# A change to a kernel

A Trainium2 kernel in raw Bass. Each change is traced through the code before it is run; then its result is given, and at the end why.

## The inputs

From the reference program:

~~~python
kernel_name = 'mk_prb_d1_jaxref_r4_1e84d6'
_drawn_inputs = setup_inputs
def setup_inputs(seed: int=0):
    np.random.seed(seed)
    _w = jnp.asarray
    def _L0_attn_setup():
        import jax, jax.numpy as jnp
        import numpy as np
        N_HEADS = 16
        HEAD_DIM = 64
        ROPE_THETA = 10000.0
        EPS = 1e-06
        def _rmsnorm(x, w):
            rms = jnp.sqrt(jnp.mean(jnp.square(x), axis=-1, keepdims=True) + EPS)
            return x / rms * w
        def _rope(x, cos, sin):
            x1, x2 = jnp.split(x, 2, axis=-1)
            return jnp.concatenate([x1 * cos - x2 * sin, x1 * sin + x2 * cos], axis=-1)
        key = jax.random.key(seed)
        ks = jax.random.split(key, 3)
        B, T, C = (2, 512, 256)
        x = jax.random.normal(ks[0], (B, T, C), dtype=jnp.float32)
        wqkv = jax.random.normal(ks[1], (3 * N_HEADS * HEAD_DIM, C), dtype=jnp.float32) * C ** (-0.5)
        wo = jax.random.normal(ks[2], (C, N_HEADS * HEAD_DIM), dtype=jnp.float32) * (N_HEADS * HEAD_DIM) ** (-0.5)
        q_norm_w = jnp.ones((HEAD_DIM,), dtype=jnp.float32)
        k_norm_w = jnp.ones((HEAD_DIM,), dtype=jnp.float32)
        return {'x': x, 'wqkv': wqkv, 'wo': wo, 'q_norm_w': q_norm_w, 'k_norm_w': k_norm_w}
    _L0_attn_in = _L0_attn_setup()
    def _L0_ffn_setup():
        import jax, jax.numpy as jnp
        import numpy as np
        B, S, H, E = (2, 2048, 256, 8)
        SCALE = 0.5
        key = jax.random.key(seed)
        k1, k2 = jax.random.split(key)
        x = jax.random.normal(k1, (B, S, H), dtype=jnp.float32)
        gate_w = jax.random.normal(k2, (E, H), dtype=jnp.float32) * 0.02
        coeff = SCALE * (1.0 + 0.05 * jnp.arange(E, dtype=jnp.float32))
        expert_w = coeff[:, None, None] * jnp.eye(H, dtype=jnp.float32)
        return {'x': x, 'gate_w': gate_w, 'expert_w': expert_w}
    _L0_ffn_in = _L0_ffn_setup()
    _d = {'L0_attn_x': _L0_attn_in['x'], 'L0_attn_wqkv': _L0_attn_in['wqkv'], 'L0_attn_wo': _L0_attn_in['wo'], 'L0_attn_q_norm_w': _L0_attn_in['q_norm_w'], 'L0_attn_k_norm_w': _L0_attn_in['k_norm_w'], 'L0_ffn_gate_w': _L0_ffn_in['gate_w'], 'L0_ffn_expert_w': _L0_ffn_in['expert_w']}
    _x0 = _d['L0_attn_x']
    _d['L0_attn_x'] = jax.random.normal(jax.random.fold_in(jax.random.key(seed), 1), (16, 512, 256), dtype=_x0.dtype)
    del _x0
    return _d
def setup_inputs(seed=0):
    import zlib
    import numpy as np
    out = dict(_drawn_inputs(seed))
    spreads = {'L0_attn_q_norm_w': (1.0, 0.6), 'L0_attn_k_norm_w': (1.0, 0.6)}
    factors = {}
    for name, (base, spread) in spreads.items():
        noise = np.random.default_rng([zlib.crc32(name.encode()), seed]).standard_normal(out[name].shape)
        drawn = base * np.exp(spread * noise) if base else spread * noise
        out[name] = jnp.asarray(drawn.astype(out[name].dtype))
    for name, factor in factors.items():
        out[name] = (out[name] * factor).astype(out[name].dtype)
    return out
~~~

## The kernel

This version passes the check below. Parts that the changes do not touch are left out, as marked.

~~~python
from contextlib import ExitStack
from functools import lru_cache
import numpy as np
import concourse.bass as bass
from concourse import mybir
from concourse.alu_op_type import AluOpType as ALU
ACT = mybir.ActivationFunctionType
AX = mybir.AxisListType
F32 = mybir.dt.float32
F32R = mybir.dt.float32r
BF16 = mybir.dt.bfloat16
U32 = mybir.dt.uint32
I32 = mybir.dt.int32
P = 128
HEADS = 16
D = 64
HEADS_OF_PAIR = 2
PAIRS = HEADS // HEADS_OF_PAIR
SCALE = D ** -0.5
RMS_EPS = 1e-6
LN_EPS = 1e-5
MASKED = -1e30
TERMS = ((0, 0), (0, 1), (1, 0))
ITEMS = (1, 3, 2, 0)
BANKS = 4
GROUP = 2
DEPTH = 3
LAST = (1, 1, 1, 2, 2, 2, 3, 3, 3, 4, 4, 4, 5, 5, 5)
STATS_PAIR = 3
NORM_PAIR = 4
XT_PAIR = 6
START_PAIR = 1
CHOOSE_PAIR = 7
# ... lines 34 to 39 left out
def block_program(nc, x, wqkv_t, wo_t, norm_w, rope_cos, rope_sin, expert_t, out):
    B, T, C = x.shape
    NT = T // P
    NC = C // P
    E = expert_t.shape[2]
    PW = 2 * D
    U = B * PAIRS
    G = B // GROUP
    GT = GROUP * NT
    NS = GT + E - 1
# ... lines 50 to 52 left out
    with ExitStack() as ctx:
        def sb(name, shape, dt=F32):
            return ctx.enter_context(nc.sbuf_tensor(name, shape, dt))
        def sem(name):
            return ctx.enter_context(nc.semaphore(name))
# ... lines 58 to 62 left out
        ident = sb("ident", [P, P])
# ... lines 64 to 72 left out
        before = sb("before", [P, E, E])
# ... lines 74 to 103 left out
        y_rows_s = sb("y_rows_s", [P, 2, C])
# ... lines 105 to 108 left out
        qk_rot = sb("qk_rot", [P, NT, 2 * PW])
# ... lines 110 to 121 left out
        w_dram = nc.dram_tensor("w_dram", [E, P, 2, NC, C], F32).ap()
        x_dram = [nc.dram_tensor(f"x_dram{n}", [NS * P, C], F32).ap() for n in range(2)]
        y_dram = [nc.dram_tensor(f"y_dram{n}", [NS * P, C], F32).ap() for n in range(2)]
        ps_s = [ctx.enter_context(nc.psum_tensor(f"ps_s{i}", [P, 2, 512], F32)) for i in range(2)]
        ps_g = [ctx.enter_context(nc.psum_tensor(f"ps_g{i}", [P, 512], F32)) for i in range(BANKS)]
# ... lines 127 to 135 left out
        s_w_free = sem("s_w_free")
# ... lines 137 to 151 left out
        s_qk_t = sem("s_qk_t")
        s_qk_hi = sem("s_qk_hi")
        s_qk_lo = sem("s_qk_lo")
# ... lines 155 to 186 left out
        s_ys = sem("s_ys")
# ... lines 188 to 196 left out
        def live(u):
            return 0 <= u < U
        def pair_of(u):
            return u % PAIRS
        def batch_of(u):
            return u // PAIRS
        def gate_cols(u):
            return E if pair_of(u) == 0 else 0
        def tile(t):
            return slice(t * P, (t + 1) * P)
        def width(k):
            return (ITEMS[k] + 1) * P
        def turns_x(u):
            return pair_of(u) == XT_PAIR and 0 <= batch_of(u) and batch_of(u) + 1 < B
        def ranks_in(u):
            return batch_of(u) // GROUP if live(u) and u % (GROUP * PAIRS) == PAIRS - 1 else None
        def slots_in(u):
            if u >= U - PAIRS:
                return ranks_in(u - 1)
            return ranks_in(u - 2)
        @lru_cache(None)
        def sorted_tiles(u):
            found = []
            for g in range(G):
                for s in range(NS):
                    if u == (U - 6 + LAST[s] if g == G - 1 else min(U - 6, g * GROUP * PAIRS + 13 + s)):
                        found.append(g * NS + s)
            return tuple(found)
        def tiles_now(u):
            return sorted_tiles(u) if u >= U - 6 else ()
        def tiles_before(u):
            return sorted_tiles(u - 1) if u - 1 < U - 6 else ()
        def back_in(u):
# ... lines 230 to 234 left out
        def added_in(u):
            for b in range(B):
                g, half = divmod(b, GROUP)
                last = U + 1 + half if g == G - 1 else min(U, g * GROUP * PAIRS + (31 if g < G - 2 else 29) + 3 * half)
                if u == last:
                    return b, (0, 1) if last >= U else (1,)
                if u == last - 1 and last < U:
                    return b, (0,)
            return None
        def projection(u):
            if not 3 <= u < U + 3:
                return None
            return divmod(u - 3, 2)
# ... lines 248 to 251 left out
        def pt_parts(k):
            return ((0, 2),) if narrow(k) else ((0, 1), (1, 2))
        def pt_count(u, k, part):
            return len(pt_parts(k)) * u + part + 1
        @lru_cache(None)
        def uses(u):
            found = []
            now = tiles_now(u)
            if live(u):
                found += ["s"]
            found += [f"ex{i}" for i in tiles_before(u)]
            if live(u - 1):
                found += ["pt3.0"]
            found += [f"xs{i}" for i in sorted_tiles(u)[0:2]]
            if turns_x(u):
                found += ["xt0", "xt1", "o", "qkv0"]
            else:
                found += ["o"] * live(u - 1) + ["qkv0"] * live(u + 2)
            found += [f"ex{i}" for i in now[0:1]] + [f"xs{i}" for i in now[2:3]]
            if live(u + 2):
                found += ["qkv1"]
            if live(u):
                found += ["pt1.0"]
            if projection(u):
                found += ["proj"]
            if ranks_in(u) is not None:
                found += ["rank"]
            found += [f"ex{i}" for i in now[1:3]]
            if live(u):
                found += ["pt0.0", "pt1.1"]
            if live(u + 1):
                found += ["kt", "qt"]
            if live(u + 2):
                found += ["qkv2", "qkv3"]
            if live(u):
                found += ["pt2.0", "pt2.1"]
            return tuple(found)
        @lru_cache(None)
        def uses_until(u):
            return NC if u < -1 else uses_until(u - 1) + len(uses(u - 1))
        def g_bank(u, use):
            return (uses_until(u) + uses(u).index(use)) % BANKS
        def qkv_bank(u, t):
            return g_bank(u - 2, f"qkv{t}")
        def qk_bank(u, n):
            return g_bank(u - 1, ("kt", "qt")[n])
        def pt_bank(u, k, part):
            return g_bank(u + 1 if k == 3 else u, f"pt{k}.{part}")
        def score_ps(u, k):
            if k == 0:
                return ps_g[g_bank(u, "s")][:, :].rearrange("p (h w) -> p h w", h=HEADS_OF_PAIR)
# ... lines 303 to 308 left out
        def scatters(u):
            for n in range(3):
                g = slots_in(u - 1 - n)
                if g is not None and g < G - 1:
                    return g, range(3 * n, min(3 * n + 3, GT))
            for n in range(3):
                g = slots_in(u - n)
                if g == G - 1:
                    return g, range(3 * n, min(3 * n + 3, GT))
            return None
        def gathers(u):
# ... lines 320 to 331 left out
        def loads(i, of=2):
            return 16 * (i // of + 1)
        STAGES = (0, 1, 2, 4, 6, PAIRS)
# ... lines 335 to 337 left out
        def weight_chunks():
            stop = [E * (p > 0) + p * 3 * PW for p in STAGES]
            one, two = stop[1], 3 * PW
            places = ((0, 0), (0, one), (0, 2 * one), (0, 2 * one + two), (1, 0), (1, 2 * two),
                      (2, 0), (3, 0), (4, 0), (2, 0))
            for n, (to, at) in enumerate(places):
                c, first, last = n % NC, stop[n // NC], stop[n // NC + 1]
                yield w_qkv[:, :, c, first:last], wqkv_t[:, c, first:last], staged[to][:, at:at + last - first]
# ... lines 346 to 417 left out
        def _(pool):
# ... lines 419 to 454 left out
            def row_deviations(b):
                pool.wait_ge(s_var_pool, b + 1)
                pool.tensor_tensor(ln_rstd[:, :], ln_ve[:, :], neg_half[:, 0, :], ALU.pow).then_inc(s_rstd_dve, 1)
# ... lines 458 to 490 left out
            def split_weights(n):
                pool.wait_ge(s_split_hi, n + 1)
                pool.tensor_tensor(w_out[:, 1, n, :], wo_raw[:, n, :], w_out[:, 0, n, :].bitcast(F32), ALU.subtract)\
                    .then_inc(s_wo_split, 1)
                pool.tensor_tensor(w_tile[:, n % 2, 1, :, :], we_raw[:, n % 2, :, :], w_tile[:, n % 2, 0, :, :].bitcast(F32),
                                   ALU.subtract).then_inc(s_we_split, 1)
            def find_tiles(g):
                def own(r):
                    r.then_inc(s_pool_self, 1)
                    pool.wait_ge(s_pool_self, seen(s_pool_self))
                pool.wait_ge(s_passed, g + 1)
                for n in (4, 2, 1):
                    own(pool.tensor_tensor(passed[:, :, 0:n], passed[:, :, 0:n], passed[:, :, n:2 * n], ALU.add))
                own(pool.tensor_scalar(tile_expert[:, :], passed[:, :, 0], float(E - 1), None, ALU.min))
                pool.tensor_copy(tile_expert_i[:, g % 2, :], tile_expert[:, :]).then_inc(s_tiles, 1)
            def start_rows(b, half):
# ... lines 507 to 511 left out
                if b == 1 and half == 0:
                    pool.wait_ge(s_w_free, 10)
                pool.tensor_tensor(acc[:, b % 4, rows, :], xin[:, rows, :], xn[:, b % GROUP, rows, :], ALU.add)\
                    .then_inc(s_x_free, 1)
            def unit(u):
# ... lines 517 to 523 left out
                    gather_rows(b, ts)
                if live(u):
                    pool.wait_ge(s_scaled_prob[1], u + 1)
                if live(u) and pair_of(u) == STATS_PAIR and batch_of(u) + 1 < B:
                    row_deviations(batch_of(u) + 1)
                if 0 <= u < E:
                    split_weights(u)
                if live(u) and pair_of(u) in (0, START_PAIR):
                    start_rows(batch_of(u), pair_of(u))
                found = ranks_in(u - 3) if u >= U - PAIRS else ranks_in(u - 2)
                if found is not None:
                    find_tiles(found)
                if live(u + 2):
                    if live(u + 1):
                        pool.wait_ge(s_qk_t, 2 * (u + 2))
                    rotate(u + 2, 0)
                    rotate(u + 2, 1)
# ... lines 541 to 555 left out
        def _(act):
            def take_xt(b):
                for c in range(NC):
                    act.wait_ge(s_xt, NC * b + c + 1)
                    act.activation(xn_t[:, 0, c, :], ps_g[xt_bank(b, c)][:, :], ACT.Copy).then_inc(s_xt_hi, 1)
            def take_qkv(u, t):
                gate = gate_cols(u)
                ps = ps_g[qkv_bank(u, t)][:, gate:]
                n = NT * u + t
                act.wait_ge(s_qkv, n + 1)
                if n >= 2:
                    act.wait_ge(s_sums, n - 1)
                act.activation(qk_sq[:, t % 2, :, 0:D], ps[:, 0:2 * PW].rearrange("p (n d) -> p n d", d=D), ACT.Square)
                if gate:
                    act.activation(scores_g[:, t, :], ps_g[qkv_bank(u, t)][:, 0:E], ACT.Copy).then_inc(s_gate, 1)
                if u >= 3:
                    act.wait_ge(s_o, u - 2)
                act.activation(v[:, u % 3, t, :], ps[:, 2 * PW:3 * PW], ACT.Copy).then_inc(s_v, 1)
            def take_qk(u, n):
                act.wait_ge(s_qk_t, 2 * u + n + 1)
                act.activation((k_t, q_t)[n][:, 0, :], ps_g[qk_bank(u, n)][:, :], ACT.Copy).then_inc(s_qk_hi, 1)
# ... lines 577 to 589 left out
            def take_pt(u, k, part):
                i, w = ITEMS[k], width(k)
                h0, h1 = pt_parts(k)[part]
                act.wait_ge(s_pt[k], pt_count(u, k, part))
                act.activation(prob_t[:, h0:h1, 0:i + 1, tile(i)],
                               ps_g[pt_bank(u, k, part)][:, 0:(h1 - h0) * w].rearrange("p (h j q) -> p h j q", h=h1 - h0, q=P),
                               ACT.Copy).then_inc(s_prob_t[k], 1)
            def scale_probs(u, k):
                w = width(k)
                act.wait_ge(s_inv[k // 2], u + 1)
                for h in range(HEADS_OF_PAIR):
                    r = act.activation(prob[:, h, prob_at(k):prob_at(k) + w], prob[:, h, prob_at(k):prob_at(k) + w], ACT.Copy,
                                       scale=sum_inv[:, k, h:h + 1])
                r.then_inc(s_scaled_prob[k], 1)
            def split_weights(n):
                act.wait_ge(s_wo_loaded, 16)
                act.activation(w_out[:, 0, n, :], wo_raw[:, n, :], ACT.Copy)
                act.wait_ge(s_we_loaded[n % 2], loads(n))
                if n >= 2:
                    act.wait_ge(s_we_stored[n % 2], loads(n - 2))
                act.activation(w_tile[:, n % 2, 0, :, :], we_raw[:, n % 2, :, :], ACT.Copy).then_inc(s_split_hi, 1)
            def take_o(u):
                act.wait_ge(s_o, u + 1)
                act.activation(o_t[:, 0, u % 4, :], ps_g[g_bank(u + 1, "o")][:, :], ACT.Copy).then_inc(s_o_hi, 1)
            def take_xs(u, i):
                act.wait_ge(s_xs_t, i + 1)
                act.activation(x_cols_s[:, i % DEPTH, 0, :, :].rearrange("p c t -> p (c t)"), ps_g[g_bank(u, f"xs{i}")][:, 0:C],
                               ACT.Copy).then_inc(s_xs_hi, 1)
            def take_ys(u, i):
                act.wait_ge(s_expert, i + 1)
                if i >= 2:
                    act.wait_ge(s_y_stored[i % 2], loads(i - 2))
                act.activation(y_rows_s[:, i % 2, :], ps_g[g_bank(u, f"ex{i}")][:, 0:C], ACT.Copy).then_inc(s_ys, 1)
            def unit(u):
                now = tiles_now(u)
                if live(u - 1):
                    take_pt(u - 1, 2, 1)
                    scale_probs(u - 1, 3)
                if 0 <= u < 4:
                    high_weights(6 + u)
                if 0 <= u < E:
                    split_weights(u)
                if live(u):
                    softmax(u, 0)
                for i in tiles_before(u):
                    take_ys(u, i)
                if live(u - 1):
                    take_pt(u - 1, 3, 0)
                if turns_x(u):
                    for i in sorted_tiles(u):
                        take_xs(u, i)
                    take_xt(batch_of(u) + 1)
                if live(u):
                    softmax(u, 1)
                for i in sorted_tiles(u)[0:2] if not turns_x(u) else ():
                    take_xs(u, i)
                if live(u):
                    softmax(u, 3)
                if live(u - 1):
                    take_o(u - 1)
                if live(u + 2):
                    take_qkv(u + 2, 0)
                for i in now[0:1]:
                    take_ys(u, i)
                for i in now[2:3]:
                    take_xs(u, i)
                if live(u):
                    scale_probs(u, 0)
                if live(u + 2):
                    take_qkv(u + 2, 1)
                if live(u):
                    if u == 0:
                        act.wait_ge(s_w_free, 4)
                    take_pt(u, 1, 0)
                    softmax(u, 2)
                for i in now[1:3]:
                    take_ys(u, i)
                if live(u):
                    take_pt(u, 0, 0)
                if live(u + 1):
                    take_qk(u + 1, 0)
                if live(u):
                    take_pt(u, 1, 1)
                if live(u + 1):
                    take_qk(u + 1, 1)
                if u == -1:
                    high_weights(4)
                    high_weights(5)
                if live(u + 2):
                    take_qkv(u + 2, 2)
                    take_qkv(u + 2, 3)
                if live(u):
                    take_pt(u, 2, 0)
            def high_weights(n):
                dst, src, raw = tuple(weight_chunks())[n]
                act.wait_ge(w_loaded[n], 16)
                act.activation(dst[:, 0, :], raw, ACT.Copy).then_inc(s_w_hi, 1)
# ... lines 687 to 694 left out
        def _(pe):
            until = [() for _ in range(BANKS)]
            def bank(i, *released):
                for sem, n in until[i]:
                    pe.wait_ge(sem, n)
                until[i] = released
                return ps_g[i]
            def product(ps, lhs, rhs, parts):
                for c in parts:
                    for a, b in TERMS:
# ... lines 705 to 707 left out
            def transpose_xn(b):
                pe.wait_ge(s_xn_pe, b + 1)
                for c in range(NC):
                    ps = bank(xt_bank(b, c), (s_xt_lo, NC * b + c + 1))
                    for t in range(NT):
                        r = pe.transpose(ps[:, tile(t)], xn[:, b % GROUP, t, tile(c)], ident[:, :])
                    r.then_inc(s_xt, 1)
            def qkv(u, t):
                b, gate = batch_of(u), gate_cols(u)
                at = E - gate + pair_of(u) * 3 * PW
                if pair_of(u) == 0 and t == 0:
                    pe.wait_ge(s_xt_lo, NC * (b + 1))
                if u in STAGES[1:-1] and t == 0:
                    pe.wait_ge(s_w_free, 2 * STAGES.index(u) + 2)
                n = NT * u + t
                product(bank(qkv_bank(u, t), (s_products, n + 1))[:, 0:gate + 3 * PW], lambda a, c: xn_t[:, a, c, tile(t)],
                        lambda w, c: w_qkv[:, w, c, at:at + gate + 3 * PW], range(NC)).then_inc(s_qkv, 1)
            def transpose_xs(u, i):
                pe.wait_ge(s_xs_loaded[i % DEPTH], loads(i, DEPTH))
                ps = bank(g_bank(u, f"xs{i}"), (s_xs_lo, i + 1))
                for c in range(NC):
                    r = pe.transpose(ps[:, tile(c)], x_rows_s[:, i % DEPTH, tile(c)], ident[:, :])
                r.then_inc(s_xs_t, 1)
            def expert(u, i):
                pe.wait_ge(s_xs_lo, i + 1)
                pe.wait_ge(s_w_tile[i % DEPTH], loads(i, DEPTH))
                product(bank(g_bank(u, f"ex{i}"), (s_ys, i + 1))[:, 0:C], lambda a, c: x_cols_s[:, i % DEPTH, a, c, :],
                        lambda w, c: w_tile[:, i % DEPTH, w, c, :], range(NC)).then_inc(s_expert, 1)
            def ranks(u):
                g, n = ranks_in(u), (GT + 1) * E
                pe.wait_ge(s_onehot, GROUP * (g + 1))
                ps = bank(g_bank(u, "rank"), (s_rank_taken, g + 1))
                pe.matmul(ps[:, 0:n], tri_b[:, :], onehot_b[:, :], start=True, stop=False, skip_group_check=True)
                for back in range(1, GT + 1):
                    r = pe.matmul(ps[:, back * E:n], ones_b[:, :], onehot_b[:, 0:n - back * E], start=False,
                                  stop=(back == GT), skip_group_check=True)
                r.then_inc(s_rank, 1)
            def project(u):
                group, half = projection(u)
                pe.wait_ge(s_o_lo, 2 * group + 2)
                pe.wait_ge(s_wo_split, pair_of(2 * group) + 2)
                ps = bank(g_bank(u, "proj"), (s_proj_added, u - 2))
                for t in (2 * half, 2 * half + 1):
                    r = product(ps[:, (t % 2) * C:(t % 2 + 1) * C], lambda a, n: o_t[:, a, (2 * group + n) % 4, tile(t)],
                                lambda w, n: w_out[:, w, pair_of(2 * group + n), :], range(2))
                r.then_inc(s_proj, 1)
            def transpose_qk(u):
                pe.wait_ge(s_scaled, u + 1)
                for n in range(2):
                    ps = bank(qk_bank(u, n), (s_qk_lo, 2 * u + n + 1))
                    for t in range(NT):
                        r = pe.transpose(ps[:, tile(t)], qk_rot[:, t, tile(1 - n)], ident[:, :])
                    r.then_inc(s_qk_t, 1)
            def scores(u):
                pe.wait_ge(s_qk_lo, 2 * (u + 1))
                if u >= 1:
                    for k in range(NT):
                        pe.wait_ge(s_prob[k], u)
                bank(g_bank(u, "s"), (s_prob[0], u + 1))
                def mask(h, k, half, first):
# ... lines 768 to 806 left out
            def transpose_probs(u, k, part):
                h0, h1 = pt_parts(k)[part]
                pe.wait_ge(s_scaled_prob[k], u + 1)
                ps = bank(pt_bank(u, k, part), (s_prob_t[k], pt_count(u, k, part)))
                for h in range(h0, h1):
                    for j in range(ITEMS[k] + 1):
                        r = pe.transpose(ps[:, tile((h - h0) * (ITEMS[k] + 1) + j)],
                                         prob[:, h, prob_at(k) + j * P:prob_at(k) + (j + 1) * P], ident[:, :])
                r.then_inc(s_pt[k], 1)
            def values(u):
                for k in range(NT):
                    pe.wait_ge(s_prob_t[k], pt_count(u, k, len(pt_parts(k)) - 1))
                ps = bank(g_bank(u + 1, "o"), (s_o_lo, u + 1))
                for j in range(NT):
                    for h in range(HEADS_OF_PAIR):
                        rows = slice(h * D, (h + 1) * D)
                        r = pe.matmul(ps[rows, j * P:], v[:, u % 3, j, rows], prob_t[:, h, j, j * P:],
                                      start=(j == 0), stop=(j == NT - 1), skip_group_check=True)
                r.then_inc(s_o, 1)
            def unit(u):
                now = tiles_now(u)
                if live(u):
                    scores(u)
                for i in tiles_before(u):
                    expert(u, i)
                if live(u - 1):
                    transpose_probs(u - 1, 3, 0)
                for i in sorted_tiles(u)[0:2]:
                    transpose_xs(u, i)
                if turns_x(u):
                    transpose_xn(batch_of(u) + 1)
                if live(u - 1):
                    values(u - 1)
                if live(u + 2):
                    qkv(u + 2, 0)
                for i in now[0:1]:
                    expert(u, i)
                for i in now[2:3]:
                    transpose_xs(u, i)
                if live(u + 2):
                    qkv(u + 2, 1)
                if live(u):
                    transpose_probs(u, 1, 0)
                if projection(u):
                    project(u)
                if ranks_in(u) is not None:
                    ranks(u)
                for i in now[1:3]:
                    expert(u, i)
                if live(u):
                    transpose_probs(u, 0, 0)
                    transpose_probs(u, 1, 1)
                if live(u + 1):
                    transpose_qk(u + 1)
                if live(u + 2):
                    qkv(u + 2, 2)
                    qkv(u + 2, 3)
                if live(u):
                    transpose_probs(u, 2, 0)
                    transpose_probs(u, 2, 1)
            pe.wait_ge(s_masks_pe, 1)
            transpose_xn(0)
            pe.wait_ge(s_w_free, 2)
            for u in units:
                unit(u)
        @block.vector
        def _(dve):
# ... lines 874 to 883 left out
            def row_means(b):
                for t in range(NT):
                    r = dve.bn_aggr(ln_mv[:, t, :], ln_stat[:, t, :])
                own(r)
                dve.tensor_scalar(ln_ve[:, :], ln_mv[:, :, 1], LN_EPS, None, ALU.add).then_inc(s_var_pool, 1)
            def normalise_x(b, ts):
                if ts.start == 0:
                    dve.wait_ge(s_rstd_dve, b + 1)
                    if b == 1:
                        dve.wait_ge(s_zeroed, 32)
                    if b >= GROUP:
                        dve.wait_ge(s_scattered[b % GROUP], 16 * NT * (b // GROUP))
                for t in ts:
                    r = dve.tensor_scalar(xn[:, b % GROUP, t, :], xin[:, t, :], ln_mv[:, t, 0:1], ln_rstd[:, t:t + 1],
                                          ALU.subtract, ALU.mult)
                if ts.stop == NT:
                    r.then_inc(s_xn_pe, 1)
            def take_xt(b):
                for c in range(NC):
                    dve.wait_ge(s_xt_hi, NC * b + c + 1)
                    dve.tensor_tensor(xn_t[:, 1, c, :], ps_g[xt_bank(b, c)][:, :],
                                      xn_t[:, 0, c, :].bitcast(F32), ALU.subtract).then_inc(s_xt_lo, 1)
# ... lines 906 to 918 left out
            def take_rank(u):
                g = ranks_in(u)
                dve.wait_ge(s_rank, g + 1)
                dve.tensor_copy(rank[:, :, :].rearrange("p t e -> p (t e)"), ps_g[g_bank(u, "rank")][:, 0:(GT + 1) * E])\
                    .then_inc(s_rank_taken, 1)
            def find_first(g):
                dve.wait_ge(s_rank_taken, g + 1)
                if g >= 1:
                    dve.wait_ge(s_tiles, g)
                own(dve.tensor_tensor(filled[:, :, :], rank[:, GT, :].unsqueeze(2).to_broadcast([P, E, GT]),
                                      thresholds[:, :].unsqueeze(1).to_broadcast([P, E, GT]), ALU.is_gt))
                own(dve.tensor_reduce(tiles_of_e[:, :], filled[:, :, :], AX.X, ALU.add))
                own(dve.tensor_tensor(earlier[:, :, :], before[:, :, :], tiles_of_e[:, :].unsqueeze(1).to_broadcast([P, E, E]),
                                      ALU.mult))
                own(dve.tensor_reduce(first_tile[:, :], earlier[:, :, :], AX.X, ALU.add))
            def find_slots(g):
                own(dve.scalar_tensor_tensor(slot_of_e[:, :, :], first_tile[:, :].unsqueeze(1).to_broadcast([P, GT, E]),
                                             float(P), rank[:, 0:GT, :], ALU.mult, ALU.add))
                own(dve.tensor_tensor(slot_of_e[:, :, :], slot_of_e[:, :, :], onehot[:, :, :], ALU.mult))
                own(dve.tensor_reduce(slot[:, :], slot_of_e[:, :, :], AX.X, ALU.add))
                dve.tensor_copy(slot_i[:, g % 2, :], slot[:, :]).then_inc(s_slots, 1)
            def find_passed(g):
                own(dve.tensor_tensor(end_tile[:, :], first_tile[:, :], tiles_of_e[:, :], ALU.add))
                dve.tensor_tensor(passed[:, :, :], tile_no[:, :].unsqueeze(2).to_broadcast([P, NS, E]),
                                  end_tile[:, :].unsqueeze(1).to_broadcast([P, NS, E]), ALU.is_ge).then_inc(s_passed, 1)
            def take_xs(u, i):
                dve.wait_ge(s_xs_hi, i + 1)
                dve.tensor_tensor(x_cols_s[:, i % DEPTH, 1, :, :].rearrange("p c t -> p (c t)"),
                                  ps_g[g_bank(u, f"xs{i}")][:, 0:C],
                                  x_cols_s[:, i % DEPTH, 0, :, :].rearrange("p c t -> p (c t)").bitcast(F32), ALU.subtract)\
                    .then_inc(s_xs_lo, 1)
# ... lines 950 to 955 left out
            def rope_products(u, t):
                n, gate = NT * u + t, gate_cols(u)
                dve.wait_ge(s_v, n + 1)
                if n >= 2:
                    dve.wait_ge(s_rot, n - 1)
                src = ps_g[qkv_bank(u, t)][:, gate:gate + 2 * PW].rearrange("p (n h d) -> p n h d", n=2, h=2)
                for dst, table in ((qk_cos, t_cos), (qk_sin, t_sin)):
                    r = dve.tensor_tensor(dst[:, t % 2, :].rearrange("p (n h d) -> p n h d", n=2, h=2), src,
                                          table[:, t, :, :].unsqueeze(2).to_broadcast([P, 2, 2, D]), ALU.mult)
                r.then_inc(s_products, 1)
                dve.tensor_reduce(ss[:, t, :], qk_sq[:, t % 2, :, :], AX.X, ALU.add).then_inc(s_sums, 1)
            def take_qk(u):
                for n, dst in enumerate((k_t, q_t)):
                    dve.wait_ge(s_qk_hi, 2 * u + n + 1)
                    dve.tensor_tensor(dst[:, 1, :], ps_g[qk_bank(u, n)][:, :], dst[:, 0, :].bitcast(F32), ALU.subtract)\
                        .then_inc(s_qk_lo, 1)
            def row_max(u, k):
                dve.wait_ge(s_scores[k], u + 1)
                if k >= 2:
                    dve.wait_ge(s_scores[5 - k], u + 1)
                dve.tensor_reduce(neg_max[:, ITEMS[k], :], score_ps(u, k), AX.X, ALU.max, negate=True).then_inc(s_max[k], 1)
            def scale_probs(u, n):
                for k in (2 * n, 2 * n + 1):
                    dve.wait_ge(s_prob[k], u + 1)
                dve.reciprocal(sum_inv[:, 2 * n:2 * n + 2, :], row_sum[:, u % 2, 2 * n:2 * n + 2, :]).then_inc(s_inv[n], 1)
                dve.wait_ge(s_inv[n], u + 1)
                for k in (2 * n, 2 * n + 1):
                    if not narrow(k):
                        w = width(k)
                        for h in range(HEADS_OF_PAIR):
                            r = dve.tensor_scalar(prob[:, h, prob_at(k):prob_at(k) + w], prob[:, h, prob_at(k):prob_at(k) + w],
                                                  sum_inv[:, k, h:h + 1], None, ALU.mult)
                        r.then_inc(s_scaled_prob[k], 1)
            def take_o(u):
                dve.wait_ge(s_o_hi, u + 1)
                dve.tensor_tensor(o_t[:, 1, u % 4, :], ps_g[g_bank(u + 1, "o")][:, :], o_t[:, 0, u % 4, :].bitcast(F32), ALU.subtract)\
                    .then_inc(s_o_lo, 1)
            def take_projection(u):
                group, half = projection(u)
                b, i = batch_of(2 * group), g_bank(u, "proj")
                rows = slice(2 * half, 2 * half + 2)
                dve.wait_ge(s_proj, u - 2)
                if pair_of(2 * group) == 0:
                    dve.wait_ge(s_x_free, 2 * b + half + 1)
                if u >= 5:
                    dve.wait_ge(s_proj_added, u - 4)
                dve.tensor_tensor(acc[:, b % 4, rows, :], ps_g[i][:, :].rearrange("p (t c) -> p t c", c=C),
                                  acc[:, b % 4, rows, :], ALU.add).then_inc(s_proj_added, 1)
            def unit(u):
# ... lines 1005 to 1007 left out
                if live(u):
                    row_max(u, 0)
                    row_max(u, 1)
                    row_max(u, 3)
                    row_max(u, 2)
                if turns_x(u):
                    for i in sorted_tiles(u):
                        take_xs(u, i)
                    take_xt(batch_of(u) + 1)
                if 0 <= u < 4:
                    low_weights(6 + u)
                if live(u) and batch_of(u) + 1 < B:
                    b = batch_of(u) + 1
# ... lines 1021 to 1026 left out
                        normalise_x(b, range(0, 2))
                    if pair_of(u) == NORM_PAIR + 1:
                        normalise_x(b, range(2, NT))
                    if pair_of(u) == CHOOSE_PAIR:
                        choose(b)
                if u == 1:
                    choose(0)
                if slots_in(u) == G - 1:
                    find_first(G - 1)
                    find_slots(G - 1)
                    find_passed(G - 1)
                elif slots_in(u) is not None and slots_in(u) < G - 1:
                    find_slots(slots_in(u))
                    find_passed(slots_in(u))
                if ranks_in(u - 1) is not None and ranks_in(u - 1) < G - 1:
                    find_first(ranks_in(u - 1))
                if live(u):
                    scale_probs(u, 0)
                for i in sorted_tiles(u)[0:2] if not turns_x(u) else ():
                    take_xs(u, i)
                if live(u - 1):
                    take_o(u - 1)
                if live(u + 2):
                    rope_products(u + 2, 0)
                for i in now[2:3]:
                    take_xs(u, i)
                if live(u + 2):
                    rope_products(u + 2, 1)
                if projection(u):
                    take_projection(u)
                if ranks_in(u) is not None:
                    take_rank(u)
                if added_in(u):
                    b, halves = added_in(u)
                    for half in halves:
                        add_experts(b, half)
                if live(u):
                    scale_probs(u, 1)
                if live(u + 1):
                    take_qk(u + 1)
                if u == -1:
                    low_weights(4)
                    low_weights(5)
                if live(u + 2):
                    rope_products(u + 2, 2)
            def low_weights(n):
                dst, src, raw = tuple(weight_chunks())[n]
                dve.wait_ge(s_w_hi, n + 1)
                dve.tensor_tensor(dst[:, 1, :], raw, dst[:, 0, :].bitcast(F32), ALU.subtract)\
                    .then_inc(s_w_free, 1)
            dve.wait_ge(s_x_first, 16)
            row_stats(0, range(NT))
# ... lines 1079 to 1097 left out
def kernel(**inputs):
# ... lines 1099 to 1101 left out
    B, T, C = x.shape
# ... lines 1103 to 1121 left out
    args = [nc.dram_tensor(k, a.shape, mybir.dt.from_np(a.dtype), kind="ExternalInput").ap() for k, a in arrays.items()]
    args.append(nc.dram_tensor("out", x.shape, F32, kind="ExternalOutput").ap())
# ... lines 1124 to 1127 left out
~~~

## The check

Each version is built for the chip and then run in the instruction-level simulator with its race detector on. The run must end, and the outputs must be finite and agree with the reference within bounds. A version can fail by a data race, a semaphore race, a deadlock, NaN or inf, wrong values, a read of memory that it has not written, or a refusal by the build. The simulator fills memory that was never written with NaN and refuses most reads of bytes that still belong to an earlier tile.

## Change 1, to the kernel above

~~~diff
--- before.py
+++ after.py
@@ -209,11 +209,13 @@
         def turns_x(u):
             return pair_of(u) == XT_PAIR and 0 <= batch_of(u) and batch_of(u) + 1 < B
         def ranks_in(u):
-            return batch_of(u) // GROUP if live(u) and u % (GROUP * PAIRS) == PAIRS - 1 else None
+            if u == U - PAIRS - 1:
+                return G - 1
+            return batch_of(u) // GROUP if live(u) and u % (GROUP * PAIRS) == PAIRS and u < U - PAIRS else None
+        def first_in(u):
+            return ranks_in(u)
         def slots_in(u):
-            if u >= U - PAIRS:
-                return ranks_in(u - 1)
-            return ranks_in(u - 2)
+            return G - 1 if u == U - PAIRS - 1 else ranks_in(u - 1) if u < U - PAIRS - 1 else None
         @lru_cache(None)
         def sorted_tiles(u):
             found = []
@@ -259,32 +261,42 @@
             now = tiles_now(u)
             if live(u):
                 found += ["s"]
-            found += [f"ex{i}" for i in tiles_before(u)]
             if live(u - 1):
-                found += ["pt3.0"]
-            found += [f"xs{i}" for i in sorted_tiles(u)[0:2]]
+                found += ["o"]
             if turns_x(u):
-                found += ["xt0", "xt1", "o", "qkv0"]
+                found += ["xt0", "xt1", "proj"] + [f"ex{i}" for i in tiles_before(u)] + ["qkv0", "qkv1", "pt1.0"]
             else:
-                found += ["o"] * live(u - 1) + ["qkv0"] * live(u + 2)
-            found += [f"ex{i}" for i in now[0:1]] + [f"xs{i}" for i in now[2:3]]
-            if live(u + 2):
-                found += ["qkv1"]
-            if live(u):
-                found += ["pt1.0"]
-            if projection(u):
-                found += ["proj"]
+                found += [f"xs{i}" for i in now[0:2]]
+                if live(u + 2):
+                    found += ["qkv0", "qkv1"]
+                if live(u):
+                    found += ["pt1.0"]
+                if projection(u):
+                    found += ["proj"]
             if ranks_in(u) is not None:
                 found += ["rank"]
+            found += [f"ex{i}" for i in now[0:1]] + [f"xs{i}" for i in now[2:3]]
+            if live(u):
+                found += ["pt0.0"]
+            if not turns_x(u):
+                found += [f"ex{i}" for i in tiles_before(u)]
+            if live(u + 1):
+                found += ["kt"]
+            if live(u):
+                found += ["pt1.1"]
+            if live(u + 1):
+                found += ["qt"]
             found += [f"ex{i}" for i in now[1:3]]
-            if live(u):
-                found += ["pt0.0", "pt1.1"]
-            if live(u + 1):
-                found += ["kt", "qt"]
             if live(u + 2):
-                found += ["qkv2", "qkv3"]
+                found += ["qkv2"]
             if live(u):
                 found += ["pt2.0", "pt2.1"]
+            if live(u + 2):
+                found += ["qkv3"]
+            if live(u):
+                found += ["pt3.0"]
+            if not now:
+                found += [f"xs{i}" for i in sorted_tiles(u)]
             return tuple(found)
         @lru_cache(None)
         def uses_until(u):
@@ -296,7 +308,7 @@
         def qk_bank(u, n):
             return g_bank(u - 1, ("kt", "qt")[n])
         def pt_bank(u, k, part):
-            return g_bank(u + 1 if k == 3 else u, f"pt{k}.{part}")
+            return g_bank(u, f"pt{k}.{part}")
         def score_ps(u, k):
             if k == 0:
                 return ps_g[g_bank(u, "s")][:, :].rearrange("p (h w) -> p h w", h=HEADS_OF_PAIR)
@@ -309,11 +321,7 @@
         def scatters(u):
             for n in range(3):
                 g = slots_in(u - 1 - n)
-                if g is not None and g < G - 1:
-                    return g, range(3 * n, min(3 * n + 3, GT))
-            for n in range(3):
-                g = slots_in(u - n)
-                if g == G - 1:
+                if g is not None:
                     return g, range(3 * n, min(3 * n + 3, GT))
             return None
         def gathers(u):
@@ -524,15 +532,14 @@
                     gather_rows(b, ts)
                 if live(u):
                     pool.wait_ge(s_scaled_prob[1], u + 1)
-                if live(u) and pair_of(u) == STATS_PAIR and batch_of(u) + 1 < B:
+                if live(u) and pair_of(u) == NORM_PAIR and batch_of(u) + 1 < B:
                     row_deviations(batch_of(u) + 1)
                 if 0 <= u < E:
                     split_weights(u)
                 if live(u) and pair_of(u) in (0, START_PAIR):
                     start_rows(batch_of(u), pair_of(u))
-                found = ranks_in(u - 3) if u >= U - PAIRS else ranks_in(u - 2)
-                if found is not None:
-                    find_tiles(found)
+                if ranks_in(u - 2) is not None:
+                    find_tiles(ranks_in(u - 2))
                 if live(u + 2):
                     if live(u + 1):
                         pool.wait_ge(s_qk_t, 2 * (u + 2))
@@ -623,63 +630,69 @@
             def unit(u):
                 now = tiles_now(u)
                 if live(u - 1):
-                    take_pt(u - 1, 2, 1)
-                    scale_probs(u - 1, 3)
+                    take_pt(u - 1, 3, 0)
+                if not tiles_now(u - 1):
+                    for i in sorted_tiles(u - 1):
+                        take_xs(u - 1, i)
                 if 0 <= u < 4:
                     high_weights(6 + u)
                 if 0 <= u < E:
                     split_weights(u)
                 if live(u):
                     softmax(u, 0)
-                for i in tiles_before(u):
-                    take_ys(u, i)
-                if live(u - 1):
-                    take_pt(u - 1, 3, 0)
-                if turns_x(u):
-                    for i in sorted_tiles(u):
-                        take_xs(u, i)
-                    take_xt(batch_of(u) + 1)
-                if live(u):
                     softmax(u, 1)
-                for i in sorted_tiles(u)[0:2] if not turns_x(u) else ():
-                    take_xs(u, i)
-                if live(u):
-                    softmax(u, 3)
                 if live(u - 1):
                     take_o(u - 1)
+                for i in now[0:2]:
+                    take_xs(u, i)
+                if turns_x(u):
+                    take_xt(batch_of(u) + 1)
+                if live(u):
+                    scale_probs(u, 0)
+                if turns_x(u):
+                    softmax(u, 3)
+                    softmax(u, 2)
+                    for i in tiles_before(u):
+                        take_ys(u, i)
                 if live(u + 2):
                     take_qkv(u + 2, 0)
+                    take_qkv(u + 2, 1)
+                if live(u) and not turns_x(u):
+                    softmax(u, 3)
+                if live(u):
+                    if u == 0:
+                        act.wait_ge(s_w_free, 4)
+                    take_pt(u, 1, 0)
+                if live(u) and not turns_x(u):
+                    softmax(u, 2)
                 for i in now[0:1]:
                     take_ys(u, i)
                 for i in now[2:3]:
                     take_xs(u, i)
                 if live(u):
-                    scale_probs(u, 0)
-                if live(u + 2):
-                    take_qkv(u + 2, 1)
-                if live(u):
-                    if u == 0:
-                        act.wait_ge(s_w_free, 4)
-                    take_pt(u, 1, 0)
-                    softmax(u, 2)
-                for i in now[1:3]:
-                    take_ys(u, i)
-                if live(u):
                     take_pt(u, 0, 0)
+                if not turns_x(u):
+                    for i in tiles_before(u):
+                        take_ys(u, i)
                 if live(u + 1):
                     take_qk(u + 1, 0)
                 if live(u):
                     take_pt(u, 1, 1)
                 if live(u + 1):
                     take_qk(u + 1, 1)
+                for i in now[1:3]:
+                    take_ys(u, i)
                 if u == -1:
                     high_weights(4)
                     high_weights(5)
                 if live(u + 2):
                     take_qkv(u + 2, 2)
+                if live(u):
+                    scale_probs(u, 3)
+                    take_pt(u, 2, 0)
+                    take_pt(u, 2, 1)
+                if live(u + 2):
                     take_qkv(u + 2, 3)
-                if live(u):
-                    take_pt(u, 2, 0)
             def high_weights(n):
                 dst, src, raw = tuple(weight_chunks())[n]
                 act.wait_ge(w_loaded[n], 16)
@@ -751,13 +764,12 @@
                     r = product(ps[:, (t % 2) * C:(t % 2 + 1) * C], lambda a, n: o_t[:, a, (2 * group + n) % 4, tile(t)],
                                 lambda w, n: w_out[:, w, pair_of(2 * group + n), :], range(2))
                 r.then_inc(s_proj, 1)
-            def transpose_qk(u):
+            def transpose_qk(u, n):
                 pe.wait_ge(s_scaled, u + 1)
-                for n in range(2):
-                    ps = bank(qk_bank(u, n), (s_qk_lo, 2 * u + n + 1))
-                    for t in range(NT):
-                        r = pe.transpose(ps[:, tile(t)], qk_rot[:, t, tile(1 - n)], ident[:, :])
-                    r.then_inc(s_qk_t, 1)
+                ps = bank(qk_bank(u, n), (s_qk_lo, 2 * u + n + 1))
+                for t in range(NT):
+                    r = pe.transpose(ps[:, tile(t)], qk_rot[:, t, tile(1 - n)], ident[:, :])
+                r.then_inc(s_qk_t, 1)
             def scores(u):
                 pe.wait_ge(s_qk_lo, 2 * (u + 1))
                 if u >= 1:
@@ -827,43 +839,53 @@
                 now = tiles_now(u)
                 if live(u):
                     scores(u)
-                for i in tiles_before(u):
-                    expert(u, i)
                 if live(u - 1):
-                    transpose_probs(u - 1, 3, 0)
-                for i in sorted_tiles(u)[0:2]:
-                    transpose_xs(u, i)
+                    values(u - 1)
                 if turns_x(u):
                     transpose_xn(batch_of(u) + 1)
-                if live(u - 1):
-                    values(u - 1)
+                    project(u)
+                    for i in tiles_before(u):
+                        expert(u, i)
+                for i in now[0:2]:
+                    transpose_xs(u, i)
                 if live(u + 2):
                     qkv(u + 2, 0)
+                    qkv(u + 2, 1)
+                if live(u):
+                    transpose_probs(u, 1, 0)
+                if projection(u) and not turns_x(u):
+                    project(u)
+                if ranks_in(u) is not None:
+                    ranks(u)
                 for i in now[0:1]:
                     expert(u, i)
                 for i in now[2:3]:
                     transpose_xs(u, i)
-                if live(u + 2):
-                    qkv(u + 2, 1)
-                if live(u):
-                    transpose_probs(u, 1, 0)
-                if projection(u):
-                    project(u)
-                if ranks_in(u) is not None:
-                    ranks(u)
+                if live(u):
+                    transpose_probs(u, 0, 0)
+                if not turns_x(u):
+                    for i in tiles_before(u):
+                        expert(u, i)
+                if live(u + 1):
+                    transpose_qk(u + 1, 0)
+                if live(u):
+                    transpose_probs(u, 1, 1)
+                if live(u + 1):
+                    transpose_qk(u + 1, 1)
                 for i in now[1:3]:
                     expert(u, i)
-                if live(u):
-                    transpose_probs(u, 0, 0)
-                    transpose_probs(u, 1, 1)
-                if live(u + 1):
-                    transpose_qk(u + 1)
                 if live(u + 2):
                     qkv(u + 2, 2)
-                    qkv(u + 2, 3)
                 if live(u):
                     transpose_probs(u, 2, 0)
                     transpose_probs(u, 2, 1)
+                if live(u + 2):
+                    qkv(u + 2, 3)
+                if live(u):
+                    transpose_probs(u, 3, 0)
+                if not now:
+                    for i in sorted_tiles(u):
+                        transpose_xs(u, i)
             pe.wait_ge(s_masks_pe, 1)
             transpose_xn(0)
             pe.wait_ge(s_w_free, 2)
@@ -1008,12 +1030,41 @@
                 if live(u):
                     row_max(u, 0)
                     row_max(u, 1)
+                if not tiles_now(u - 1):
+                    for i in sorted_tiles(u - 1):
+                        take_xs(u - 1, i)
+                if live(u):
                     row_max(u, 3)
                     row_max(u, 2)
+                if u == U - PAIRS - 1:
+                    choose(B - 1)
+                if live(u):
+                    scale_probs(u, 0)
+                if live(u - 1):
+                    take_o(u - 1)
+                for i in now[0:2]:
+                    take_xs(u, i)
                 if turns_x(u):
-                    for i in sorted_tiles(u):
-                        take_xs(u, i)
                     take_xt(batch_of(u) + 1)
+                    take_projection(u)
+                if live(u + 2):
+                    rope_products(u + 2, 0)
+                    rope_products(u + 2, 1)
+                if projection(u) and not turns_x(u):
+                    take_projection(u)
+                for i in now[2:3]:
+                    take_xs(u, i)
+                if ranks_in(u) is not None:
+                    take_rank(u)
+                if live(u):
+                    scale_probs(u, 1)
+                if live(u + 1):
+                    take_qk(u + 1)
+                if u == -1:
+                    low_weights(4)
+                    low_weights(5)
+                if live(u + 2):
+                    rope_products(u + 2, 2)
                 if 0 <= u < 4:
                     low_weights(6 + u)
                 if live(u) and batch_of(u) + 1 < B:
@@ -1027,48 +1078,19 @@
                         normalise_x(b, range(0, 2))
                     if pair_of(u) == NORM_PAIR + 1:
                         normalise_x(b, range(2, NT))
-                    if pair_of(u) == CHOOSE_PAIR:
+                    if pair_of(u) == CHOOSE_PAIR and b < B - 1:
                         choose(b)
                 if u == 1:
                     choose(0)
-                if slots_in(u) == G - 1:
-                    find_first(G - 1)
-                    find_slots(G - 1)
-                    find_passed(G - 1)
-                elif slots_in(u) is not None and slots_in(u) < G - 1:
+                if first_in(u) is not None:
+                    find_first(first_in(u))
+                if slots_in(u) is not None:
                     find_slots(slots_in(u))
                     find_passed(slots_in(u))
-                if ranks_in(u - 1) is not None and ranks_in(u - 1) < G - 1:
-                    find_first(ranks_in(u - 1))
-                if live(u):
-                    scale_probs(u, 0)
-                for i in sorted_tiles(u)[0:2] if not turns_x(u) else ():
-                    take_xs(u, i)
-                if live(u - 1):
-                    take_o(u - 1)
-                if live(u + 2):
-                    rope_products(u + 2, 0)
-                for i in now[2:3]:
-                    take_xs(u, i)
-                if live(u + 2):
-                    rope_products(u + 2, 1)
-                if projection(u):
-                    take_projection(u)
-                if ranks_in(u) is not None:
-                    take_rank(u)
                 if added_in(u):
                     b, halves = added_in(u)
                     for half in halves:
                         add_experts(b, half)
-                if live(u):
-                    scale_probs(u, 1)
-                if live(u + 1):
-                    take_qk(u + 1)
-                if u == -1:
-                    low_weights(4)
-                    low_weights(5)
-                if live(u + 2):
-                    rope_products(u + 2, 2)
             def low_weights(n):
                 dst, src, raw = tuple(weight_chunks())[n]
                 dve.wait_ge(s_w_hi, n + 1)
~~~

### Trace

1. Hunks in order.
 - `ranks_in`, `first_in`, `slots_in`: the ranking units.
 - `uses(u)`: rotation order of the four `ps_g` banks.
 - `pt_bank`: `pt3.0` belongs to unit u.
 - `scatters`: one loop.
 - Pool: `row_deviations` moves to NORM_PAIR, and `find_tiles` uses `ranks_in(u - 2)`.
 - ACT `unit`: evacuation order (`take_pt`, `take_xs`, `take_ys`, `take_qkv`, softmax).
 - `transpose_qk(u, n)`: split per n.
 - PE `unit`: new order.
 - DVE `unit`: new order, with ranking work after the rope products.

 Constants: U=128, G=8, GT=8, NS=15, NC=2, DEPTH=3, BANKS=4.

2. Does the PE order equal `uses`?
 - Ordinary unit, both sides: s, o, now xs[0:2], qkv0, qkv1, pt1.0, proj, rank, ex now[0:1], xs now[2:3], pt0.0, ex before, kt, pt1.1, qt, ex now[1:3], qkv2, pt2.0, pt2.1, qkv3, pt3.0, late xs.
 - Turning unit (6, 14 ... 118): s, o, xt0, xt1, proj, ex before, qkv0, qkv1, pt1.0, then the same tail. `projection(u)` is not None there because 3 <= u < 131.
 - The orders agree, and each `bank(...)` waits on the previous tenant of its own bank.

3. Ranking units.
 - `ranks_in` gives u=8, 24, ..., 104 for g=0..6, and 119 for g=7.
 - u=8: `choose(1)` ran on DVE at u=7, so `s_onehot` 2 can be reached.
 - u=119: `choose(15)` stands before `take_rank`. The gate columns of unit 120 were taken in unit 118. PE `ranks` waits for 16 one-hots, and DVE reaches that after its row maxima, which need only `scores(119)`, issued earlier on PE.
 - `slots_in` gives 9, 25, ..., 105 and 119. `find_tiles` runs at 10, ..., 106 and 121.
 - `find_first(7)` waits `s_tiles` 7, given at 106. No cycle appears. The body of `choose` is left out.

4. Row deviations. Pool does them early in pair 4. DVE waits on `s_rstd_dve` in `normalise_x` late in pair 4. Pool's preceding wait is `s_scaled_prob[1]`, raised by DVE `scale_probs(u, 0)` before that point. This closes without a cycle.

5. Probabilities.
 - `pt3.0` now follows ACT `scale_probs(u, 3)`, whose `s_inv[1]` comes from DVE `scale_probs(u, 1)` in the same unit.
 - ACT `take_pt(u-1, 3, 0)` precedes `softmax(u, 0)`.
 - The next unit's `take_pt(u, 1, 0)` writes `prob_t` only after `s_pt[1]`, which PE raises after `values(u-1)`. Matmuls complete in program order by the Trainium skill's TensorE page, so that reuse is ordered.

6. Late xs tiles. For u < 122, `transpose_xs` ends unit u, both `take_xs` calls come at the start of u+1, and the expert runs in the middle of u+1. At u=123 `tiles_now(122)` is non-empty, so nothing is taken twice. These counts agree.

7. The seam at u=122. `sorted_tiles` for g=6 uses min(122, 109+s).
 - s=12 gives unit 121, tile 6*15+12 = 102.
 - s=13 and s=14 give unit 122, tiles 103 and 104.
 - `LAST` starts at 1, so g=7 begins at 123.
 - Hence `tiles_now(122)` = (103, 104). `tiles_before(122)` = `sorted_tiles(121)` = (102,), since 121 < 122. Both are non-empty in this one unit.
 - In the old PE code `tiles_before` came first. In the new code `for i in now[0:1]: expert(u, i)` runs first, then `transpose_probs(u, 0, 0)`, then `tiles_before`. Experts are therefore issued 101, 103, 102, 104.

8. Do the counts survive that? `product(...).then_inc(s_expert, 1)` is counted, and every reader treats count i+1 as "tile i done".
 - After 0..101 the count is 102. Expert 103 makes it 103, and expert 102 makes it 104.
 - ACT `take_ys(103)` waits for `s_expert` 104, so it waits for both experts. `take_ys(102)` then waits for 103, already met.
 - Does this deadlock? Positions in unit 122: qkv0 4, qkv1 5, pt1.0 6, proj 7, ex103 8, pt0.0 9, ex102 10, kt 11, pt1.1 12, qt 13, ex104 14.
 - ex102 needs the bank of pt1.0, which ACT releases before `take_ys(103)`. pt0.0 needs the bank of qkv1, released by DVE. There is no cycle.

9. PSUM release. ex102 registers `(s_ys, 103)`, which `take_ys(103)` already meets. ex104 reuses that bank, but pt1.1 before it on PE waits for `(s_ys, 104)` because it reuses ex103's bank. So PSUM stays ordered by accident.

10. SBUF `y_rows_s`.
 - ACT writes slot 1 for tile 103 and `s_ys` becomes 103. After `take_pt(u, 0, 0)` it writes slot 0 for tile 102 and `s_ys` becomes 104.
 - The count that meant "tile 102 is in slot 0" is now reached with slot 0 still holding tile 100.
 - A store of tile 102 that follows the same i+1 convention as `(s_ys, i + 1)` may start its DMA read of slot 0 while ACT writes it. The body of `store` is left out. The printed semaphore offers no per-tile distinction, and `s_y_stored[i % 2]` with `loads(i - 2)` shows stores counted in tile order.

11. SBUF `w_tile`.
 - Tiles 102 and 105 share slot 0 of DEPTH 3. Its reuse must be gated by completed experts, and count 103 used to mean expert 102 was finished.
 - Now 103 is reached when only expert 103 is finished, while expert 102 has yet to read `w_tile[:, 0]`. `expert` waits with >= on `s_w_tile`, so it would not notice a refill.
 - The body of `fetch` is left out, so its exact wait is not established. The same inversion may expose it.

12. Is `x_cols_s` exposed as well? Tile 105 is transposed on PE in unit 123, after expert 102, and `take_xs` waits on that transpose. This closes.

13. Weights. `low_weights(6 + u)` moves late in units 0..3. `qkv(4, 0)` in unit 2 waits for 8, given by units 0 and 1. `qkv(6, 0)` in unit 4 waits for 10, given by units 2 and 3. No cycle.

14. Weighing. Rotation, ranking and evacuation close. The fault is the swap of tiles 102 and 103 in unit 122 against counting semaphores `s_expert` and `s_ys`. It does not stall, so it should show as unordered accesses to `y_rows_s` slot 0 or `w_tile` slot 0, which the race detector meets before any value comparison. The remaining doubt is the unseen waits of the store and the fetch. The forecast is a data race.

Verdict before the run: it fails with a data race (chance of passing: 22 in 100).

### Result

The version failed with a data race.

~~~text
RaceCondition: Single-core race (core 0)
READ(y_rows_s) without proper synchronization with prior op WRITE(y_rows_s) which is Activation instruction #3903, but this READ is only synchronized with Activation instructions through #3901. The current op is SDMA packets on HWDGE queue of SP (qSPDynamicHW) engines 0,1,2,3,4,5,6,7,8,9,10,11,12,13,14,15 (#372 on engine 0).
Prior Instruction I-14828 : ACT Activation wait:S[s_y_stored0]>=816 out=[dt.float32@y_rows_s_set:[[512, 128], [1, 256]]] in=[dt.float32@ps_g3_set:[[512, 128], [1, 256]], 0, 1, 0] func=ActivationFunctionType.Copy  update:S[s_ys]++1
Current Instruction I-2659 :  SP DMACopy wait:S[s_ys]>=103 out=[dt.float32@y_dram0_set+393216:[[256, 128], [1, 256]]] in=[dt.float32@y_rows_s_set:[[512, 128], [1, 256]]] queue=qSPDynamicHW mode=Copy oob_is_err=True cce_op=AluOpType.bypass single_packet=False ant_dge_precooked=True  update:S[s_y_stored0]+=16
~~~

## Trying a fix

Steps 7, 8 and 10 found this. The store's `S[s_ys]>=103`, at `y_dram0` offset 393216 = 12 * 128 * 256, is tile 102's. Tile 103 raises that count while ACT #3903 still fills slot 0. Tile 102 has to precede 103 in `uses`, PE and ACT.

~~~diff
--- before.py
+++ after.py
@@ -276,9 +276,9 @@
             if ranks_in(u) is not None:
                 found += ["rank"]
+            if not turns_x(u):
+                found += [f"ex{i}" for i in tiles_before(u)]
             found += [f"ex{i}" for i in now[0:1]] + [f"xs{i}" for i in now[2:3]]
             if live(u):
                 found += ["pt0.0"]
-            if not turns_x(u):
-                found += [f"ex{i}" for i in tiles_before(u)]
             if live(u + 1):
                 found += ["kt"]
@@ -666,4 +666,7 @@
                 if live(u) and not turns_x(u):
                     softmax(u, 2)
+                if not turns_x(u):
+                    for i in tiles_before(u):
+                        take_ys(u, i)
                 for i in now[0:1]:
                     take_ys(u, i)
@@ -672,7 +675,4 @@
                 if live(u):
                     take_pt(u, 0, 0)
-                if not turns_x(u):
-                    for i in tiles_before(u):
-                        take_ys(u, i)
                 if live(u + 1):
                     take_qk(u + 1, 0)
@@ -858,4 +858,7 @@
                 if ranks_in(u) is not None:
                     ranks(u)
+                if not turns_x(u):
+                    for i in tiles_before(u):
+                        expert(u, i)
                 for i in now[0:1]:
                     expert(u, i)
@@ -864,7 +867,4 @@
                 if live(u):
                     transpose_probs(u, 0, 0)
-                if not turns_x(u):
-                    for i in tiles_before(u):
-                        expert(u, i)
                 if live(u + 1):
                     transpose_qk(u + 1, 0)
~~~

Unit 122 now issues and evacuates 102, 103, 104, so `s_expert` and `s_ys` again name tiles, which also guards the likely refill of `w_tile`. The three lists stay equal. In unit 122 `ex102` and `ex103` reuse the banks of `qkv0` and `qkv1`, released by DVE; `pt1.1` reuses that of `ex102`, already evacuated. Earlier ordinary units also rotate differently, without a visible cycle. The risk is a hidden fault in units 123 onward or in left-out code. Chance of passing: 77 in 100.

The patched version passed the check.

The run confirms that tile order in units with both `tiles_before` and `now` removes the race, and the check found no other fault behind it; the patched version was not run on a chip. It cures the fault. It gives up the change's place for earlier experts, behind `pt0.0`, in each non-turning unit that has one, although just unit 122 needed that. The `w_tile` refill rests on left-out lines. In the cause, "while ACT #3903 still fills slot 0" is loose about time: tile 103 raises the count before #3903 writes.

## Why change 1 failed

The rule, visible in the code and the message, is that a count on a shared semaphore names a tile only if the increments come in tile order. Before the change PE and ACT both handled `tiles_before` ahead of `now`, and with that order the store's wait for 103 meant that tile 102 was in slot 0. A chip would be exposed too: nothing keeps the DMA from reading slot 0 before tile 102 lands there, so old rows can be stored (not run).

The trace in hindsight. The forecast was right. Steps 7 and 10 decided it, and both hold.

Step 10 rested on the left-out `store`. The message settles that doubt by showing which count the store of tile 102 waits for.

Step 11 rested on the left-out `fetch`, and a `w_tile` race was not shown by any run. The patched version restores the order of tiles 102 and 103, so that inversion is gone there.

The failing run reached unit 122, which supports the finding of no stall up to that store in steps 3, 4, 8 and 13. The patched version ran to its end, with the expert of tile 102 moved in front of that of tile 103.

To carry over. When a change moves work that bumps a shared counting semaphore, list the item order on each engine in the unit where two schedules meet, and check that count i+1 still means item i.
